# A change to a kernel

A Trainium2 kernel in raw Bass. Each change is traced through the code before it is run; then its result is given, and at the end why.

## The inputs

The reference program's inputs, by name, type and shape:

~~~text
x: float32 [16, 128, 256]
ctx_1024: float32 [16, 128, 256]
g_xattn: float32 [2]
g_ffn: float32 [2]
L0_xattn_Wq: float32 [256, 256]
L0_xattn_bq: float32 [256]
L0_xattn_Wk: float32 [256, 256]
L0_xattn_bk: float32 [256]
L0_xattn_Wv: float32 [256, 256]
L0_xattn_bv: float32 [256]
L0_xattn_Wo: float32 [256, 256]
L0_xattn_bo: float32 [256]
L0_ffn_shared_w1: float32 [512, 256]
L0_ffn_shared_w2: float32 [256, 512]
L0_ffn_expert_w1: float32 [8, 512, 256]
L0_ffn_expert_w2: float32 [8, 256, 512]
L0_ffn_router_w: float32 [8, 256]
L0_ffn_ln_gamma: float32 [256]
L0_ffn_ln_beta: float32 [256]
L1_xattn_gamma_media: float32 [256]
L1_xattn_beta_media: float32 [256]
L1_xattn_gamma_lat: float32 [256]
L1_xattn_beta_lat: float32 [256]
L1_xattn_Wq: float32 [256, 1024]
L1_xattn_bq: float32 [1024]
L1_xattn_Wkv: float32 [256, 2048]
L1_xattn_bkv: float32 [2048]
L1_xattn_Wo: float32 [1024, 256]
L1_xattn_bo: float32 [256]
L1_ffn_proj_w: float32 [8, 256]
L1_ffn_proj_b: float32 [8]
L1_ffn_expert_bias: float32 [8]
L1_ffn_fc1_w: float32 [8, 512, 256]
L1_ffn_fc1_b: float32 [8, 512]
L1_ffn_fc2_w: float32 [8, 256, 512]
L1_ffn_fc2_b: float32 [8, 256]
L1_ffn_sh1_w: float32 [1024, 256]
L1_ffn_sh1_b: float32 [1024]
L1_ffn_sh2_w: float32 [256, 1024]
L1_ffn_sh2_b: float32 [256]
~~~

## The kernel

This version passes the check below. Parts that the changes do not touch are left out, as marked.

~~~python
from contextlib import ExitStack
import concourse.bass as bass
from concourse import mybir
F32 = mybir.dt.float32
F32R = mybir.dt.float32r
BF16 = mybir.dt.bfloat16
I32 = mybir.dt.int32
U32 = mybir.dt.uint32
ALU = mybir.AluOpType
ACT = mybir.ActivationFunctionType
AX = mybir.AxisListType
P = 128
LN_EPS = 1e-5
PARTS3 = ((0, 0), (0, 1), (1, 0))
def at_least(eng, sem, value):
    if isinstance(value, int) and value <= 0:
        return
    eng.wait_ge(sem, value)
# ... lines 19 to 27 left out
    def __init__(self, eng, sem, base=0):
        self.eng, self.sem, self.base, self.n = eng, sem, base, 0
# ... lines 30 to 33 left out
def norm_length(twice):
    return 15 + (twice > 0)
def norm_step(dve, n, stats, mean, rstd, tmp, twice):
    a, b, v = tmp
    n = n if twice > 0 or n < 4 else n + 1
    if n == 0:
        dve.tensor_tensor(mean, stats[:, :, 1], stats[:, :, 4], ALU.add)
        dve.tensor_tensor(a, stats[:, :, 1], stats[:, :, 4], ALU.subtract)
        return dve.tensor_tensor(v, stats[:, :, 2], stats[:, :, 5], ALU.add)
    if n == 1:
        dve.tensor_scalar(mean, mean, 0.5, None, ALU.mult)
        return dve.scalar_tensor_tensor(out=b, in0=a, scalar=0.25, in1=a, op0=ALU.mult, op1=ALU.mult)
    if n == 2:
        return dve.scalar_tensor_tensor(out=v, in0=v, scalar=1.0 / 256, in1=b, op0=ALU.mult, op1=ALU.add)
    if n == 3:
        return dve.tensor_scalar(a if twice > 0 else v, v, LN_EPS, None, ALU.add)
    if n == 4:
        ins = dve.scalar_tensor_tensor(out=v[:, 0:twice], in0=a[:, 0:twice], scalar=LN_EPS, in1=v[:, 0:twice], op0=ALU.mult, op1=ALU.add)
        return dve.tensor_copy(v[:, twice:], a[:, twice:]) if twice < v.shape[1] else ins
    if n == 5:
        return dve.tensor_scalar(a.bitcast(I32), v.bitcast(I32), 1, None, ALU.logical_shift_right)
    if n == 6:
        return dve.tensor_scalar(rstd.bitcast(I32), a.bitcast(I32), -1.0, float(0x5F3759DF), ALU.mult, ALU.add)
    turn = (n - 7) % 3
    if turn == 0:
        return dve.tensor_tensor(a, rstd, rstd, ALU.mult)
    if turn == 1:
        return dve.scalar_tensor_tensor(out=b, in0=a, scalar=-0.5, in1=v, op0=ALU.mult, op1=ALU.mult)
    return dve.scalar_tensor_tensor(out=rstd, in0=b, scalar=1.5, in1=rstd, op0=ALU.add, op1=ALU.mult)
# ... lines 63 to 65 left out
def program(nc, A, out):
    NB, S, D = A["x"].shape
    assert S == P and D == 256
    KD = D // P
    ctx = ExitStack()
    def sb(name, shape, dt=F32, where=ctx, side="left"):
        return where.enter_context(nc.sbuf_tensor(name, shape, dt, side=side))
    def ps(name, shape, dt=F32, where=ctx):
        return where.enter_context(nc.psum_tensor(name, shape, dt))
    def sem(name, where=ctx):
        return where.enter_context(nc.semaphore(name))
    with ctx:
        x_sb = sb("x_sb", [P, NB, D])
        m1 = sorted_tokens(nc, A, NB, D)
        rows = sb("rows", [P, NB, m1["ROW"]])
        ctx_sb = rows[:, :, 0:D]
        ident = sb("ident", [P, P])
        gates = sb("gates", [P, 4])
        mean, rstd, stats = sb("mean", [P, 2 * NB]), sb("rstd", [P, 2 * NB]), sb("stats", [P, 2 * NB, 6])
        nt2 = [sb(f"norm_tmp{i}", [P, 2 * NB]) for i in range(3)]
        (x_mean, c_mean), (x_rstd, c_rstd) = ((t[:, 0:NB], t[:, NB:2 * NB]) for t in (mean, rstd))
        x_stats, c_stats = stats[:, 0:NB, :], stats[:, NB:2 * NB, :]
        nt = [t[:, 0:NB] for t in nt2]
# ... lines 89 to 92 left out
        with ExitStack() as over, ExitStack() as ahead, ExitStack() as early:
            NE, F, _ = A["L0_ffn_expert_w1"].shape
            KF = F // P
            m0 = dict(w1t=sb("m0_w1t", [P, NE + 1, KD, F], F32R, early), w2t=sb("m0_w2t", [P, NE + 1, KF, D], F32R, early),
# ... lines 97 to 100 left out
                      xg=nc.dram_tensor("m0_sorted", ((NB + NE) * P, D), F32, kind="Internal").ap())
# ... lines 102 to 111 left out
def attention_0(nc, A, sb, ps, sem, NB, D, KD, x_sb, ctx_sb, ident, gates, x_mean, x_rstd, c_mean, c_rstd,
                x_stats, c_stats, nt, m0):
    NH = 16
    HD = D // NH
    NG = 4
    NQK, NV = 3, 4
    NE, F = A["L0_ffn_expert_w1"].shape[:2]
    KF = F // P
    NHALF, NRAW = 2 * (NE + 1), 3
    w1t, w2t, s1, s2, ones, zeros, xg = (m0[n] for n in ("w1t", "w2t", "s1", "s2", "ones", "zeros", "xg"))
    with ExitStack() as c:
        W = {n: sb(f"a0_w{n}", [P, KD, D], F32, c) for n in "qkvo"}
        bqk = sb("a0_bqk", [P, 2, KD], F32, c)
        bv, bo = sb("a0_bv", [P, D], F32, c), sb("a0_bo", [P, D], F32, c)
# ... lines 126 to 166 left out
        def steps(do):
# ... lines 168 to 178 left out
        with nc.Block() as block:
            @block.sync
            def _(sp):
# ... lines 182 to 192 left out
                def load_raw(h):
                    e, w, (rows, _) = half(h)
                    at_least(sp, s["tern_done"], h - NRAW + 1)
                    src = A[("L0_ffn_shared_w1", "L0_ffn_shared_w2")[w]] if e == NE else A[("L0_ffn_expert_w1", "L0_ffn_expert_w2")[w]][e]
# ... lines 197 to 218 left out
            def _(pool):
# ... lines 220 to 241 left out
                def below(h):
# ... lines 243 to 245 left out
                    for n in range(rows):
                        own = slice(n * width, (n + 1) * width)
# ... lines 248 to 261 left out
            def _(act):
# ... lines 263 to 306 left out
                def keep(h):
                    e, w, _ = half(h)
                    act.wait_ge(s["turned"], h + 1)
                    dst = w1t[:, e, :, :].rearrange("p k f -> p (k f)") if w == 0 else w2t[:, e, :, :].rearrange("p k f -> p (k f)")
                    act.activation(dst, psQ[:].rearrange("p a m t -> p (a m t)").bitcast(BF16), ACT.Copy).then_inc(s["kept"], 1)
# ... lines 312 to 334 left out
            def _(dve):
                k = Steps(dve, s["dve_steps"])
                def entry(n):
# ... lines 338 to 361 left out
                def normed(i):
# ... lines 363 to 382 left out
                def split(i):
                    dve.wait_ge(s["max_done"], 2 * i + 2)
                    if i == 0:
                        dve.wait_ge(s["zeroed"], 1)
                    at_least(dve, s["nmt_done"], i)
                    dve.tensor_copy(nmw[:, :, 0:NG], nmax[:]).then_inc(s["nm_hi"], 1)
                    dve.wait_ge(s["nm_hi"], i + 1)
                    dve.tensor_tensor(nmw[:, :, NG:2 * NG], nmax[:], nmw[:, :, 0:NG].bitcast(F32), ALU.subtract).then_inc(s["nm_done"], 1)
# ... lines 391 to 416 left out
                def signs(h):
# ... lines 418 to 420 left out
                    for n in range(rows):
                        own = slice(n * width, (n + 1) * width)
# ... lines 423 to 455 left out
            def _(pe):
# ... lines 457 to 487 left out
                def scores(i, ph, less, less_ph):
# ... lines 489 to 500 left out
                    own, other = (2 * ph, 2 * ph + 1), (2 * less_ph, 2 * less_ph + 1)
# ... lines 502 to 522 left out
                def weigh(i):
# ... lines 524 to 528 left out
                    for m in range(2):
                        for par in range(2):
                            for part in range(2):
                                for r in range(NG):
                                    n = 8 * m + 2 * r + par
                                    own = v2[i % NV][:, n // 2, 2 * HD * par:2 * HD * (par + 1)] if part == 0 else ones2[:, par, :]
# ... lines 535 to 597 left out
def mixture_0(nc, A, sb, ps, sem, NB, D, KD, x_sb, ctx_sb, ident, gates, x_mean, x_rstd, c_mean, c_rstd,
              x_stats, c_stats, nt, over, ahead, cleared, m0, both):
    NE = A["L0_ffn_expert_w1"].shape[0]
    F = A["L0_ffn_expert_w1"].shape[1]
    KF = F // P
    NT = NB + NE
    SH = NE
    w1t, w2t, s1, s2, gamma, beta, router, ones, upper, xg = (
        m0[n] for n in ("w1t", "w2t", "s1", "s2", "gamma", "beta", "router", "ones", "upper", "xg"))
    yg = nc.dram_tensor("m0_expert_out", (NT * P, D), F32, kind="Internal").ap()
# ... lines 608 to 613 stand in the diff
        scattered = sem("m0_scattered")
        with ExitStack() as turned:
            hT = [sb(f"m0_hT{n}", [P, KD, NB, P], F32R, turned) for n in ("hi", "lo")]
            token_norms(nc, sb, ps, sem, NB, D, KD, x_sb, ident, x_mean, x_rstd, both, n_sb, hT,
# ... lines 618 to 627 stand in the diff
def token_norms(nc, sb, ps, sem, NB, D, KD, x_sb, ident, x_mean, x_rstd, norms, n_sb, hT,
                logits, router, gamma, beta, NE, tag, twice):
    with ExitStack() as c:
# ... lines 631 to 634 left out
        s = {n: sem(f"{tag}_n_{n}", c) for n in ("steps normed kept turned scaled split scored logits_out".split())}
        with nc.Block() as block:
            @block.vector
            def _(dve):
                k = Steps(dve, s["steps"])
                norm_steps(dve, k, *norms, twice)
                base = k.n
                def norm(i, b, first=False):
                    if not first:
                        dve.wait_ge(s["turned"], i - 1)
                        dve.wait_ge(s["kept"], i - 1)
                    dve.tensor_scalar(n_t[b][:], x_sb[:, i, :], x_mean[:, bass.ds(i, 1)], x_rstd[:, bass.ds(i, 1)],
                                      ALU.subtract, ALU.mult).then_inc(s["normed"], 1)
                def split(i, b):
                    dve.wait_ge(s["scaled"], i + 1)
                    k = Steps(dve, s["steps"], base + i)
                    k.step(dve.tensor_copy(hT[0][:, :, i, :], h[b][:]))
                    dve.tensor_tensor(hT[1][:, :, i, :], h[b][:], hT[0][:, :, i, :].bitcast(F32), ALU.subtract)\
                       .then_inc(s["split"], 1)
# ... lines 654 to 677 left out
                        pool.tensor_copy(n_sb[:, i * 2 + b, 0:D], n_t[b][:]).then_inc(s["kept"], 1)
# ... lines 679 to 742 left out
        after = sb("r0_after", [P, NT, NE], F32, c)
# ... lines 744 to 764 left out
                k = Steps(dve, s["steps"])
# ... lines 766 to 801 left out
def shared_ternary(nc, sb, ps, sem, NB, D, KD, KF, SH, hT, w1t, w2t, s1, s2, gates, x_sb, n_sb, pos, xg, scattered):
    with ExitStack() as c:
        NQ = KF // 2
        PAIRS = NB // 2
# ... lines 806 to 812 left out
        with nc.Block() as block:
# ... lines 814 to 819 left out
            def _(pe):
# ... lines 821 to 830 left out
                def down(i, b):
# ... lines 832 to 865 left out
            def _(dve):
                def split(i, b):
                    at_least(dve, s["down"], (i - 1) * 2)
                    for q in range(NQ):
                        own = slice(2 * q, 2 * q + 2)
                        dve.wait_ge(s["silu"], i * NQ + q + 1)
                        dve.tensor_copy(gs[b][0][:, own, :], g[b][:, own, :]).then_inc(s["g_hi"], 1)
                        dve.wait_ge(s["g_hi"], i * NQ + q + 1)
                        dve.tensor_tensor(gs[b][1][:, own, :], g[b][:, own, :], gs[b][0][:, own, :].bitcast(F32), ALU.subtract)\
# ... lines 875 to 895 stand in the diff
    with ExitStack() as c:
        NIN = 4
# ... lines 898 to 909 left out
        s = {n: sem(f"e0_{n}", c) for n in names}
        x_in, y_out = [sem(f"e0_in{i}", c) for i in range(NIN)], [s["out0"], s["out1"]]
        LAG_UP, LAG_TURN2, LAG_DOWN, LAG_OUT = 2, 4, 6, 7
        def steps(step):
# ... lines 914 to 917 left out
        with nc.Block() as block:
            @block.sync
            def _(sp):
# ... lines 921 to 927 left out
                def load_weights(n):
                    NI = A["L1_xattn_Wq"].shape[1]
                    if n < 2:
                        own = slice(n * NI, (n + 1) * NI)
                        sp.dma_start(weights["kv"][:, :, own], A["L1_xattn_Wkv"].rearrange("(k p) n -> p k n", p=P)[:, :, own])\
                          .then_inc(loaded["kv"], 16)
                    elif n == 2:
# ... lines 935 to 940 stand in the diff
                    if there(t - LAG_OUT):
                        store(t - LAG_OUT)
                    if there(t + NIN - 1):
# ... lines 944 to 949 stand in the diff
                def turn(j):
                    b = j % 2
# ... lines 952 to 956 left out
                def up(j):
                    b = j % 2
                    e = pe.value_load(owner[0:1, j:j + 1], min_val=0, max_val=SH - 1)
                    pe.wait_ge(s["split"], j + 1)
# ... lines 961 to 971 left out
                def down(j):
# ... lines 973 to 1021 left out
            def _(dve):
                def split(j):
                    b = j % 2
                    dve.wait_ge(s["scaled"], j + 1)
                    at_least(dve, s["up"], j - 1)
                    k = Steps(dve, s["steps"], j)
                    k.step(dve.tensor_copy(hs[b][0][:], h[b][:]))
                    dve.tensor_tensor(hs[b][1][:], h[b][:], hs[b][0][:].bitcast(F32), ALU.subtract).then_inc(s["split"], 1)
# ... lines 1030 to 1049 left out
                steps(step)
# ... lines 1051 to 1054 left out
def attention_1(nc, A, sb, ps, sem, NB, D, KD, x_sb, ctx_sb, ident, gates, x_mean, x_rstd, c_mean, c_rstd,
                x_stats, c_stats, nt, ahead, cleared, begun, m1, m):
    DH = 128
    NI = A["L1_xattn_Wq"].shape[1]
    NH = NI // DH
    PAIRS = NB // 2
    scale = float(DH) ** -0.5
# ... lines 1062 to 1070 stand in the diff
        def gather(pool, i):
            pool.indirect_dma_start(results[:, i, :], None, made, bass.IndirectOffsetOnAxis(ap=pos[:, i:i + 1], axis=0)).then_inc(gathered[i], 16)
        def combine(dve, i, combined):
# ... lines 1074 to 1105 stand in the diff
                    for j in range(NH // 2):
                        at_least(pe, s["v_done"], j - 1)
                        for t in range(2):
                            for a in range(KD):
                                cols = slice(NI + (2 * j + t) * DH, NI + (2 * j + t + 1) * DH)
                                ins = pe.transpose(psW[j % 2][:, t, a * P:(a + 1) * P], rawkv[:, a, cols], ident[:])
                        ins.then_inc(s["v_turned"], 1)
                    pe.wait_ge(o_in, 16)
                    for h in range(NH):
                        if h % 2 == 0:
                            pe.wait_ge(s["v_done"], h // 2 + 1)
                        at_least(pe, s["n_lo"], h - 2)
                        for a in range(KD):
                            ins = pe.matmul(psN[h % 3][:, a, :], vT[:, h, a * P:(a + 1) * P], rawo[:, h, :], start=True, stop=True)
                        ins.then_inc(s["n_done"], 1)
                    pe.wait_ge(s["bv_wide"], 1)
                    for h in range(NH):
                        ins = pe.matmul(psB[:], bvw[:, h, :], rawo[:, h, :], start=(h == 0), stop=(h == NH - 1))
                    ins.then_inc(s["b_done"], 1)
                @block.scalar
# ... lines 1126 to 1144 stand in the diff
                    def product(h):
                        dve.wait_ge(s["n_hi"], h + 1)
                        dve.tensor_tensor(nw[1][:, :, h, :], psN[h % 3][:], nw[0][:, :, h, :].bitcast(F32), ALU.subtract)\
                           .then_inc(s["n_lo"], 1)
                    k = Steps(dve, s["steps"])
                    dve.wait_ge(s["q_hi"], 1)
                    dve.scalar_tensor_tensor(out=flat(wq[1]), in0=flat(rawq[:]), scalar=scale, in1=flat(wq[0]).bitcast(F32),
                                             op0=ALU.mult, op1=ALU.subtract)
                    dve.wait_ge(s["k_hi"], 1)
                    dve.tensor_tensor(wk[1], rawkv[:, :, 0:NI], wk[0].bitcast(F32), ALU.subtract)
                    for i in range(READY):
                        combine(dve, i, s["combined"])
                    for i in range(READY):
# ... lines 1158 to 1171 stand in the diff
                    dve.wait_ge(s["b_sum"], 1)
                    dve.tensor_scalar(bo[:], bo[:], gates[:, 1:2], None, ALU.mult)
        ahead.close()
# ... lines 1175 to 1182 stand in the diff
        k_ = [[sb(f"a1_k{n}{i}", [P, 2, 2 * P], F32R, c) for n in ("hi", "lo")] for i in range(2)]
        probs = [sb(f"a1_probs{i}", [P, 2, 2 * P], F32, c) for i in range(2)]
        pT = [[sb(f"a1_pT{n}{i}", [P, 2, 2, 2, P], F32R, c) for n in ("hi", "lo")] for i in range(2)]
        u = [[sb(f"a1_u{n}{i}", [P, KD, 2 * P], F32R, c) for n in ("hi", "lo")] for i in range(2)]
        NU = PAIRS * NH
# ... lines 1188 to 1193 left out
        names = ("centred normed resid kv_turned kv_hi kv_lo tok_hi tok_lo k_done k_hi k_lo q_done q_hi q_lo s_done max_done "
                 "exp_done rsum_done p_done t_done pt_hi pt_lo u_done u_hi u_lo y_done x_done const_done zeroed w1_in w2_in w_hi "
                 "m1_in m1_const stats_done chain combined entered links").split()
        s = {n: sem(f"a1_{n}", c) for n in names}
# ... lines 1198 to 1200 left out
        NORM_AT, TURN_AT, TOKENS_AT = {0: 0, 2: 1}, {3: 0, 5: 1}, {4: 0, 6: 1}
        def coming(n, table):
            h, pair = n % NH, n // NH + 1
            return 2 * pair + table[h] if h in table and n < NU and pair < PAIRS else None
        def turned_before(n):
            return 2 + sum(coming(m, TURN_AT) is not None for m in range(min(n, NU)))
        with nc.Block() as block:
            @block.sync
            def _(sp):
                with nc.allow_non_contiguous_dma(reason="a few hundred small parameters"):
                    for dst, src in ((m["b1"][:], A["L1_ffn_sh1_b"].rearrange("(k p) -> p k", p=P)),
# ... lines 1212 to 1215 left out
                        sp.dma_start(dst, src).then_inc(s["m1_in"], 16)
                TP, RT = CAP // P, 2 * NB // NE
                sp.wait_ge(s["const_done"], 3)
                for e in range(NE):
                    sp.wait_ge(s["k_done"], e * NU // NE + 1)
                    rows = xg[e * CAP:(e + 1) * CAP]
                    with nc.allow_non_contiguous_dma(reason="a few numbers to a slot"):
# ... lines 1223 to 1228 left out
                sp.wait_ge(s["combined"], NB - READY)
                sp.dma_start(raw[0].rearrange("p (k f) -> p k f", k=KD), A["sh1_T"].rearrange("(k p) f -> p k f", p=P)).then_inc(s["w1_in"], 16)
                sp.dma_start(raw[1].rearrange("p (k d) -> p k d", d=D), A["sh2_T"].rearrange("(k p) d -> p k d", p=P)).then_inc(s["w2_in"], 16)
                sp.wait_ge(s["zeroed"], NE * 48)
                sp.wait_ge(s["m1_in"], 80)
# ... lines 1234 to 1240 stand in the diff
                        for m in range(2):
                            ins = pe.transpose(psT[:, a, m, :], kv[b % 2][:, m, a * P:(a + 1) * P], ident[:])
                    ins.then_inc(s["kv_turned"], 1)
                def keys(n):
                    pair, h = divmod(n, NH)
# ... lines 1246 to 1248 left out
                    for m, (a, (x, y)) in enumerate([(a, xy) for a in range(KD) for xy in PARTS3]):
                        ins = pe.matmul(psK[:].rearrange("p b t -> p (b t)"), wk[x][:, a, h * DH:(h + 1) * DH],
# ... lines 1251 to 1321 left out
            def _(act):
                def stage_kv(b):
                    pair, bb = divmod(b, 2)
                    act.wait_ge(s["kv_turned"], b + 1)
                    at_least(act, s["q_done"], (pair - 1) * NH)
                    act.activation(kvT[pair % 2][0][:, :, bb, :, :].rearrange("p a m t -> p a (m t)"),
# ... lines 1328 to 1334 stand in the diff
                    act.wait_ge(s["k_done"], n + 1)
                    at_least(act, s["s_done"], n - 1)
                    act.activation(k_[n % 2][0][:], psK[:], ACT.Identity, bias=bk[:, n % NH:n % NH + 1]).then_inc(s["k_hi"], 1)
                def queries(n):
                    act.wait_ge(s["q_done"], n + 1)
                    act.activation(q[n % 2][0][:], psQ[:], ACT.Identity, bias=bq[:, n % NH:n % NH + 1]).then_inc(s["q_hi"], 1)
# ... lines 1341 to 1346 left out
                def turn(n):
# ... lines 1348 to 1350 left out
                    act.activation(pT[gr % 2][0][:, :, :, hh, :], psT[:], ACT.Copy).then_inc(s["pt_hi"], 1)
# ... lines 1352 to 1355 left out
                def round_weights(w):
                    act.wait_ge(s["w1_in" if w == 0 else "w2_in"], 16)
                    act.wait_ge(s["q_done"], NU)
                    act.activation(m["w1" if w == 0 else "w2"][:, 0, :], raw[w], ACT.Copy).then_inc(s["w_hi"], 1)
# ... lines 1360 to 1362 left out
                for n in range(UNITS):
# ... lines 1364 to 1368 left out
                    if coming(n, TOKENS_AT) is not None:
                        stage_tokens(coming(n, TOKENS_AT))
                    if coming(n, TURN_AT) is not None:
                        stage_kv(coming(n, TURN_AT))
# ... lines 1373 to 1375 left out
                        turn(n - LAG_T)
                    if 0 <= n - NU - 1 < 2:
# ... lines 1378 to 1385 stand in the diff
                pool.affine_select(out=m["upper"][:], in_=m["ones"][:], compare_op=ALU.is_gt, fill=0.0, base=0,
                                   pattern=[[1, P]], channel_multiplier=-1).then_inc(s["m1_const"], 1)
                pool.memset(m["rows"][:, :, D:], 0.0)
                pool.memset(zeros[:], 0.0).then_inc(s["const_done"], 1)
                pool.memset(spare[:], 0).then_inc(s["const_done"], 1)
                pool.wait_ge(s["const_done"], 2)
# ... lines 1392 to 1419 stand in the diff
                    lanes = lambda t: t.rearrange("p a m t -> p a (m t)")
                    dve.tensor_tensor(lanes(kvT[pair % 2][1][:, :, bb, :, :]), lanes(psT[:]),
                                      lanes(kvT[pair % 2][0][:, :, bb, :, :]).bitcast(F32), ALU.subtract).then_inc(s["kv_lo"], 1)
                def keys(n):
                    dve.wait_ge(s["k_hi"], n + 1)
                    dve.scalar_tensor_tensor(out=k_[n % 2][1][:], in0=psK[:], scalar=bk[:, n % NH:n % NH + 1],
                                             in1=k_[n % 2][0][:].bitcast(F32), op0=ALU.add, op1=ALU.subtract).then_inc(s["k_lo"], 1)
                def queries(n):
                    dve.wait_ge(s["q_hi"], n + 1)
                    dve.scalar_tensor_tensor(out=q[n % 2][1][:], in0=psQ[:], scalar=bq[:, n % NH:n % NH + 1],
                                             in1=q[n % 2][0][:].bitcast(F32), op0=ALU.add, op1=ALU.subtract).then_inc(s["q_lo"], 1)
# ... lines 1431 to 1440 left out
                def turn(n):
                    gr, hh = divmod(n, 2)
                    dve.wait_ge(s["pt_hi"], n + 1)
                    dve.tensor_tensor(pT[gr % 2][1][:, :, :, hh, :], psT[:], pT[gr % 2][0][:, :, :, hh, :].bitcast(F32),
                                      ALU.subtract).then_inc(s["pt_lo"], 1)
                def weigh(ch):
                    dve.wait_ge(s["u_hi"], ch + 1)
                    dve.tensor_tensor(u[ch % 2][1][:], psU[ch % 2][:], u[ch % 2][0][:].bitcast(F32), ALU.subtract).then_inc(s["u_lo"], 1)
                def residual(pair):
                    dve.wait_ge(s["y_done"], (pair + 1) * NH)
                    dve.wait_ge(s["resid"], 2 * pair + 2)
                    own = x_sb[:, 2 * pair:2 * pair + 2, :]
                    dve.scalar_tensor_tensor(out=own, in0=psY[:], scalar=gates[:, 1:2], in1=own,
                                             op0=ALU.mult, op1=ALU.add).then_inc(s["x_done"], 1)
                def statistics(pair):
                    dve.wait_ge(s["x_done"], pair + 1)
                    for b in (2 * pair, 2 * pair + 1):
                        ins = dve.bn_stats(x_stats[:, b, :], x_sb[:, b, :])
                    ins.then_inc(s["stats_done"], 1)
                def lower_weights(w):
# ... lines 1461 to 1478 stand in the diff
                    if n == 0:
                        dve.wait_ge(s["stats_done"], PAIRS - 1)
                    else:
                        dve.wait_ge(s["chain"], n)
                    norm_step(dve, n, *before).then_inc(s["chain"], 1)
# ... lines 1484 to 1491 stand in the diff
                    if n < NU:
                        keys(n)
                    if 0 <= n - LAG_S < NU:
                        maximum(n - LAG_S)
# ... lines 1496 to 1502 stand in the diff
                        normalize(n - LAG_S)
# ... lines 1504 to 1506 left out
                        turn(n - LAG_T)
# ... lines 1508 to 1519 stand in the diff
                    if n in (NU, NU + 1, NU + 2):
# ... lines 1521 to 1526 left out
def sorted_tokens(nc, A, NB, D):
    NE = A["fc1_T"].shape[0]
    NTOK, ROW = NB * P, D + 16
    CAP = -(-(-(-NTOK * 2 // NE) * 5) // 4)
    NSLOT = NE * CAP
    return dict(NE=NE, CAP=CAP, ROW=ROW, xg=nc.dram_tensor("m1_sorted", (NSLOT + 2 * NTOK, ROW), F32, kind="Internal").ap(),
                yg=nc.dram_tensor("m1_results", (2 * NTOK + NSLOT, D), F32, kind="Internal").ap())
def feed_forward_1(nc, A, sb, ps, sem, NB, D, KD, x_sb, ident, gates, x_stats, x_mean, x_rstd, nt, m1, m, out):
    NE, CAP, ROW, xg, yg = (m1[n] for n in ("NE", "CAP", "ROW", "xg", "yg"))
    F, KS = A["fc1_T"].shape[2], A["sh1_T"].shape[1] // P
    NTOK, NSLOT = NB * P, NE * CAP
    PAIRS, NQ, KF, NT, HALF = NB // 2, KS // 2, F // P, CAP // P, CAP // 2
    NC, NG, NY, NI = 2 * KF, 4, 4, 4
    assert CAP % P == 0 and HALF <= 512 and KD * F == KF * D and NQ == NG
    rows_sb, b2s, ones, upper, b1, proj, pb, eb = (m[n] for n in ("rows", "b2s", "ones", "upper", "b1", "proj", "pb", "eb"))
    with ExitStack() as c:
# ... lines 1543 to 1577 left out
        marks, tot, pre0, pre1, rank, hots, own = (sb(f"r1_{n}", [P, 2, NB, NE], F32, c)
                                                   for n in "marks tot pre0 pre1 rank hots own".split())
        kept, least = sb("r1_kept", [P, NB, NE], F32, c), sb("r1_least", [P, NB, NE], F32, c)
        ws, wk = sb("r1_ws", [P, 2, NB], F32, c), sb("r1_wk", [P, 2, NB], F32, c)
# ... lines 1582 to 1612 left out
        PG = NB // GROUPS
# ... lines 1614 to 1632 left out
        with nc.Block() as block:
            @block.sync
            def _(sp):
# ... lines 1636 to 1645 left out
                def load_results(n):
                    done = (NE - 1 + n) * NT
                    for b in range(NY):
                        sp.wait_ge(y_out[b], (done + NY - 1 - b) // NY * 16)
                    dst = rows_sb[:, :, 0:D] if n == 0 else results[:]
                    for j in range(GROUPS):
                        own = slice(j * PG, (j + 1) * PG)
# ... lines 1653 to 1680 left out
                for j in range(GROUPS):
                    own = slice(j * PG, (j + 1) * PG)
# ... lines 1683 to 1686 left out
            def _(pe):
# ... lines 1688 to 1698 left out
                def down(i, j):
# ... lines 1700 to 1864 left out
            def _(pool):
                def tag(n, h):
                    own = slice(h * NB // 2, (h + 1) * NB // 2)
# ... lines 1868 to 1903 left out
                done = 0
# ... lines 1905 to 1918 left out
            def _(dve):
                k = Steps(dve, s["steps"])
                def split(i, q):
                    dve.wait_ge(s["g_hi"], i * NQ + q + 1)
                    dve.tensor_tensor(gs[i % 2][1][:, 2 * q:2 * q + 2, :], g[q % 2], gs[i % 2][0][:, 2 * q:2 * q + 2, :].bitcast(F32),
                                      ALU.subtract).then_inc(s["g_lo"], 1)
                def keep(i, j):
                    n = 2 * i + j
                    dve.wait_ge(s["down"], n + 1)
                    dve.scalar_tensor_tensor(out=x_sb[:, n, :], in0=psY[j][:, 0, :], scalar=gates[:, 3:4], in1=x_sb[:, n, :],
                                             op0=ALU.mult, op1=ALU.add).then_inc(s["kept"], 1)
# ... lines 1930 to 1934 left out
                def rows_in():
                    steps = norm_length(0)
# ... lines 1937 to 2126 left out
    A = {k[3:]: nc.dram_tensor(k, v.shape, mybir.dt.from_np(v.dtype), kind="ExternalInput").ap() for k, v in arrays.items()}
# ... lines 2128 to 2130 left out
~~~

## The check

Each version is built for the chip and then run in the instruction-level simulator with its race detector on. The run must end, and the outputs must be finite and agree with the reference within bounds. A version can fail by a data race, a semaphore race, a deadlock, NaN or inf, wrong values, a read of memory that it has not written, or a refusal by the build. The simulator fills memory that was never written with NaN and refuses most reads of bytes that still belong to an earlier tile. The race detector takes semaphore waits and drains, with what follows from them, as order. Queue order serves between TensorE's matmuls and transposes, except in the row-tile case below; on another engine it does not order a compute instruction's write after an earlier compute instruction's read, whatever the distance. It also counts as data races, when nothing orders them, two engines on one PSUM bank and 32-partition quadrant, reads included; two matmuls from different row tiles of one tiling mode into one bank and quadrant; and two Pool instructions in which different Q7 cores both read or both write the same 16 partitions, the cores being counted from each operand's start partition. A wait on an engine's compute instruction covers its earlier compute instructions. Most reads of SBUF or PSUM bytes last written under another tensor's name are refused, padding included.

## Change 1, to the kernel above

~~~diff
--- before.py
+++ after.py
@@ -608,6 +608,10 @@
     n_sb = sb("m0_n", [P, NB, D], F32, over, "right")
     prob = sb("m0_prob", [P, NB], F32, over, "right")
     pos = sb("m0_pos", [P, NB], U32, over, "right")
+    NH = A["L1_xattn_bq"].shape[0] // P
+    weights = dict(bq=sb("a1_bq", [P, NH], F32, over, "right"), bk=sb("a1_bk", [P, NH], F32, over, "right"),
+                   bv=sb("a1_bv", [P, NH], F32, over, "right"), bo=sb("a1_bo", [P, D], F32, over, "right"),
+                   gam=sb("a1_gam", [P, 2, D], F32, over, "right"), bet=sb("a1_bet", [P, 2, D], F32, over, "right"))
     with ExitStack() as c:
         logits = sb("m0_logits", [P, NB, NE], F32, c)
         owner = sb("m0_owner", [P, NT], I32, c)
@@ -618,10 +622,10 @@
                         logits, router, gamma, beta, NE, "m0", NB)
             route_top1(nc, sb, ps, sem, NB, NE, NT, D, logits, prob, pos, owner, ones, upper, gates, cleared)
             shared_ternary(nc, sb, ps, sem, NB, D, KD, KF, SH, hT, w1t, w2t, s1, s2, gates, x_sb, n_sb, pos, xg, scattered)
-        weights = dict(q=sb("a1_rawq", [P, KD, A["L1_xattn_Wq"].shape[1]], F32, ahead, "right"),
+        weights.update(q=sb("a1_rawq", [P, KD, A["L1_xattn_Wq"].shape[1]], F32, ahead, "right"),
                        kv=sb("a1_rawkv", [P, KD, A["L1_xattn_Wkv"].shape[1]], F32, ahead, "right"),
                        o=sb("a1_rawo", [P, A["L1_xattn_Wo"].shape[0] // P, D], F32, ahead, "right"))
-        loaded = {n: sem(f"a1w_{n}_in", ahead) for n in weights}
+        loaded = {n: sem(f"a1w_{n}_in", ahead) for n in ("q", "kv", "o", "small")}
         expert_tiles(nc, sb, ps, sem, NB, NT, D, KD, KF, SH, s2, s1, w1t, w2t, gamma, beta, ident, owner,
                      xg, yg, scattered, A, weights, loaded)
     return dict(n_sb=n_sb, prob=prob, pos=pos, yg=yg, weights=weights, loaded=loaded)
@@ -875,21 +879,26 @@
                            .then_inc(s["g_lo"], 1)
                 def keep(i):
                     for j in range(2):
-                        n = 2 * i + j
-                        dve.wait_ge(s["down"], n + 1)
-                        at_least(dve, s["added"], n - 1)
+                        dve.wait_ge(s["down"], i * 2 + j + 1)
+                        at_least(dve, s["added"], i * 2 + j - 1)
                         dve.tensor_tensor(y[j][:], psY[j][:], s2g[:], ALU.mult).then_inc(s["kept"], 1)
                     for j in range(2):
-                        n = 2 * i + j
-                        dve.wait_ge(s["kept"], n + 1)
-                        dve.tensor_tensor(x_sb[:, n, :], x_sb[:, n, :], y[j][:], ALU.add).then_inc(s["added"], 1)
+                        dve.wait_ge(s["kept"], i * 2 + j + 1)
+                        dve.tensor_tensor(x_sb[:, i * 2 + j, :], x_sb[:, i * 2 + j, :], y[j][:], ALU.add).then_inc(s["added"], 1)
                 dve.tensor_scalar(s2g[:], s2[:, SH, :], gates[:, 2:3], None, ALU.mult).then_inc(s["s2g"], 1)
                 dve.wait_ge(s["s2g"], 1)
-                for i in range(PAIRS + 1):
-                    if i < PAIRS:
-                        split(i, i % 2)
-                    if i > 0:
-                        keep(i - 1)
+                split(0, 0)
+                split(1, 1)
+                keep(0)
+                split(2, 0)
+                keep(1)
+                split(3, 1)
+                with dve.Fori(2, PAIRS // 2) as i:
+                    for b in range(2):
+                        keep(i * 2 + b - 2)
+                        split(i * 2 + b, b)
+                for b in range(2):
+                    keep(PAIRS - 2 + b)
 def expert_tiles(nc, sb, ps, sem, NB, NT, D, KD, KF, SH, s2, s1, w1t, w2t, gamma, beta, ident, owner,
                  xg, yg, scattered, A, weights, loaded):
     F = KF * P
@@ -935,6 +944,18 @@
                         sp.dma_start(weights["q"][:], A["L1_xattn_Wq"].rearrange("(k p) n -> p k n", p=P)).then_inc(loaded["q"], 16)
                     else:
                         sp.dma_start(weights["o"][:], A["L1_xattn_Wo"].rearrange("(h p) n -> p h n", p=P)).then_inc(loaded["o"], 16)
+                def load_small():
+                    NI = A["L1_xattn_Wq"].shape[1]
+                    with nc.allow_non_contiguous_dma(reason="a few hundred small parameters"):
+                        for dst, src in ((weights["bq"][:], A["L1_xattn_bq"].rearrange("(h p) -> p h", p=P)),
+                                         (weights["bk"][:], A["L1_xattn_bkv"][0:NI].rearrange("(h p) -> p h", p=P)),
+                                         (weights["bv"][:], A["L1_xattn_bkv"][NI:2 * NI].rearrange("(h p) -> p h", p=P)),
+                                         (weights["bo"][:], A["L1_xattn_bo"].partition_broadcast(P)),
+                                         (weights["gam"][:, 0, :], A["L1_xattn_gamma_media"].partition_broadcast(P)),
+                                         (weights["gam"][:, 1, :], A["L1_xattn_gamma_lat"].partition_broadcast(P)),
+                                         (weights["bet"][:, 0, :], A["L1_xattn_beta_media"].partition_broadcast(P)),
+                                         (weights["bet"][:, 1, :], A["L1_xattn_beta_lat"].partition_broadcast(P))):
+                            sp.dma_start(dst, src).then_inc(loaded["small"], 16)
                 for j in range(NIN - 1):
                     load(j)
                 def step(t):
@@ -944,6 +965,8 @@
                         load(t + NIN - 1)
                     if t in (4, 8, 12, 16):
                         load_weights(t // 4 - 1)
+                    if t == 18:
+                        load_small()
                 steps(step)
             @block.tensor
             def _(pe):
@@ -1062,9 +1085,9 @@
     with ExitStack() as c:
         wq, wk = ([w[:, n, :].rearrange("p (k n) -> p k n", k=KD) for n in range(2)] for w in (m["w1"], m["w2"]))
         nw = [sb(f"a1_nw{n}", [P, KD, NH, D], F32R, c) for n in ("hi", "lo")]
-        bq, bk = sb("a1_bq", [P, NH], F32, c), sb("a1_bk", [P, NH], F32, c)
-        bo = sb("a1_bo", [P, D], F32, c)
-        gam, bet = sb("a1_gam", [P, 2, D], F32, c), sb("a1_bet", [P, 2, D], F32, c)
+        bq, bk, bv, bo, gam, bet = (begun["weights"][n] for n in "bq bk bv bo gam bet".split())
+        centred = sb("a1_centred", [P, 2, D], F32, c)
+        kv = [sb(f"a1_kv{i}", [P, 2, D], F32, c) for i in range(2)]
         results, prob, pos, made = (begun[n] for n in ("n_sb", "prob", "pos", "yg"))
         gathered = [sem(f"e0_gathered{i}") for i in range(NB)]
         READY = 4
@@ -1074,32 +1097,32 @@
             dve.wait_ge(gathered[i], 16)
             dve.scalar_tensor_tensor(out=x_sb[:, i, :], in0=results[:, i, :], scalar=prob[:, i:i + 1],
                                      in1=x_sb[:, i, :], op0=ALU.mult, op1=ALU.add).then_inc(combined, 1)
+        def norm(dve, b, centre, normed):
+            for m_, (src, mean) in enumerate(((ctx_sb, c_mean), (x_sb, x_mean))):
+                ins = dve.scalar_tensor_tensor(out=centred[:, m_, :], in0=src[:, b, :], scalar=mean[:, b:b + 1],
+                                               in1=gam[:, m_, :], op0=ALU.subtract, op1=ALU.mult)
+            ins.then_inc(centre, 1)
+            dve.wait_ge(centre, b + 1)
+            for m_, rstd in enumerate((c_rstd, x_rstd)):
+                ins = dve.scalar_tensor_tensor(out=kv[b % 2][:, m_, :], in0=centred[:, m_, :], scalar=rstd[:, b:b + 1],
+                                               in1=bet[:, m_, :], op0=ALU.mult, op1=ALU.add)
+            ins.then_inc(normed, 1)
+            dve.wait_ge(normed, b + 1)
         with ExitStack() as r:
             rawq, rawkv, rawo = (begun["weights"][n] for n in ("q", "kv", "o"))
             vT = sb("a1_vT", [P, NH, D], F32, r)
-            bv = sb("a1_bv", [P, NH], F32, r)
             bvw = sb("a1_bvw", [P, NH, P], F32, r)
             psW = [ps(f"a1_psW{i}", [P, 2, D], F32, r) for i in range(2)]
             psN = [ps(f"a1_psN{i}", [P, KD, D], F32, r) for i in range(3)]
             psB = ps("a1_psB", [P, D], F32, r)
-            names = "small_in q_hi k_hi steps combined stats_done bv_wide v_turned v_done n_done n_hi n_lo b_done b_sum".split()
+            names = "q_hi k_hi steps combined stats_done bv_wide v_turned v_done n_done n_hi n_lo b_done b_sum centred normed".split()
             s = {n: sem(f"a1w_{n}", r) for n in names}
-            q_in, kv_in, o_in = (begun["loaded"][n] for n in ("q", "kv", "o"))
+            q_in, kv_in, o_in, small_in = (begun["loaded"][n] for n in ("q", "kv", "o", "small"))
             flat = lambda t: t.rearrange("p a n -> p (a n)")
             with nc.Block() as block:
                 @block.sync
                 def _(sp):
-                    with nc.allow_non_contiguous_dma(reason="a few hundred small parameters"):
-                        for dst, src in ((bq[:], A["L1_xattn_bq"].rearrange("(h p) -> p h", p=P)),
-                                         (bk[:], A["L1_xattn_bkv"][0:NI].rearrange("(h p) -> p h", p=P)),
-                                         (bv[:], A["L1_xattn_bkv"][NI:2 * NI].rearrange("(h p) -> p h", p=P)),
-                                         (bo[:], A["L1_xattn_bo"].partition_broadcast(P)),
-                                         (gam[:, 0, :], A["L1_xattn_gamma_media"].partition_broadcast(P)),
-                                         (gam[:, 1, :], A["L1_xattn_gamma_lat"].partition_broadcast(P)),
-                                         (bet[:, 0, :], A["L1_xattn_beta_media"].partition_broadcast(P)),
-                                         (bet[:, 1, :], A["L1_xattn_beta_lat"].partition_broadcast(P))):
-                            sp.dma_start(dst, src).then_inc(s["small_in"], 16)
-                    sp.wait_ge(s["small_in"], 128)
+                    sp.wait_ge(small_in, 128)
                 @block.tensor
                 def _(pe):
                     pe.wait_ge(kv_in, 32)
@@ -1126,19 +1149,19 @@
                 def _(act):
                     act.wait_ge(q_in, 16)
                     act.activation(flat(wq[0]), flat(rawq[:]), ACT.Copy, scale=scale).then_inc(s["q_hi"], 1)
+                    act.wait_ge(kv_in, 32)
+                    act.activation(wk[0], rawkv[:, :, 0:NI], ACT.Copy).then_inc(s["k_hi"], 1)
                     for j in range(NH // 2):
                         act.wait_ge(s["v_turned"], j + 1)
                         act.activation(vT[:, 2 * j:2 * j + 2, :], psW[j % 2][:], ACT.Copy).then_inc(s["v_done"], 1)
-                    act.wait_ge(kv_in, 32)
-                    act.activation(wk[0], rawkv[:, :, 0:NI], ACT.Copy).then_inc(s["k_hi"], 1)
                     for h in range(NH):
                         act.wait_ge(s["n_done"], h + 1)
                         act.activation(nw[0][:, :, h, :], psN[h % 3][:], ACT.Copy).then_inc(s["n_hi"], 1)
                 @block.gpsimd
                 def _(pool):
-                    for i in range(READY):
+                    for i in range(NB):
                         gather(pool, i)
-                    pool.wait_ge(s["small_in"], 128)
+                    pool.wait_ge(small_in, 128)
                     pool.tensor_copy(bvw[:], bv[:].unsqueeze(2).to_broadcast([P, NH, P])).then_inc(s["bv_wide"], 1)
                 @block.vector
                 def _(dve):
@@ -1158,14 +1181,15 @@
                         dve.wait_ge(s["combined"], i + 1)
                         ins = dve.bn_stats(x_stats[:, i, :], x_sb[:, i, :])
                     ins.then_inc(s["stats_done"], 1)
-                    product(0)
                     dve.wait_ge(s["stats_done"], 1)
                     ready = (x_stats[:, 0:READY, :], x_mean[:, 0:READY], x_rstd[:, 0:READY], [t[:, 0:READY] for t in nt], 0)
                     for n in range(norm_length(0)):
                         k.step(norm_step(dve, n, *ready))
-                        if n % 2 == 1 and n // 2 + 1 < NH:
-                            product(n // 2 + 1)
-                    dve.wait_ge(s["small_in"], 128)
+                    dve.wait_ge(small_in, 128)
+                    for b in range(2):
+                        norm(dve, b, s["centred"], s["normed"])
+                    for h in range(NH):
+                        product(h)
                     dve.tensor_scalar(bq[:], bq[:], scale, None, ALU.mult)
                     dve.wait_ge(s["b_done"], 1)
                     dve.tensor_tensor(bo[:], psB[:], bo[:], ALU.add).then_inc(s["b_sum"], 1)
@@ -1175,8 +1199,6 @@
         raw = [results[:].rearrange("p b d -> p (b d)")[:, n * KD * NI:(n + 1) * KD * NI] for n in range(2)]
         NE, CAP, ROW, xg, yg = (m1[n] for n in ("NE", "CAP", "ROW", "xg", "yg"))
         zeros, spare = sb("a1_zeros", [P, D], F32, c), sb("a1_spare", [P, NE * CAP // P, ROW - D], I32, c)
-        centred = sb("a1_centred", [P, 2, D], F32, c)
-        kv = [sb(f"a1_kv{i}", [P, 2, D], F32, c) for i in range(2)]
         tok = [[sb(f"a1_tok{n}{i}", [P, 2, 2, D], F32R, c) for n in ("hi", "lo")] for i in range(2)]
         kvT = [[sb(f"a1_kvT{n}{i}", [P, KD, 2, 2, P], F32R, c) for n in ("hi", "lo")] for i in range(2)]
         q = [[sb(f"a1_q{n}{i}", [P, 2, P], F32R, c) for n in ("hi", "lo")] for i in range(2)]
@@ -1234,7 +1256,7 @@
             @block.tensor
             def _(pe):
                 def turn_kv(b, probs_turned):
-                    pe.wait_ge(s["normed"], b + 1)
+                    at_least(pe, s["normed"], b + 1 if b >= 2 else 0)
                     at_least(pe, s["kv_lo"], b)
                     at_least(pe, s["pt_lo"], probs_turned)
                     for a in range(KD):
@@ -1328,7 +1350,7 @@
                                    psT[:].rearrange("p a m t -> p a (m t)"), ACT.Copy).then_inc(s["kv_hi"], 1)
                 def stage_tokens(b):
                     pair, bb = divmod(b, 2)
-                    act.wait_ge(s["normed"], b + 1)
+                    at_least(act, s["normed"], b + 1 if b >= 2 else 0)
                     at_least(act, s["u_done"], (pair - 1) * NH)
                     act.activation(tok[pair % 2][0][:, bb, :, :], kv[b % 2][:], ACT.Copy).then_inc(s["tok_hi"], 1)
                 def keys(n):
@@ -1378,8 +1400,6 @@
                         round_weights(n - NU - 1)
             @block.gpsimd
             def _(pool):
-                for i in range(READY, NB):
-                    gather(pool, i)
                 recycle(nc, pool, cleared)
                 pool.memset(m["ones"][:], 1.0).then_inc(s["m1_const"], 1)
                 pool.wait_ge(s["m1_const"], 1)
@@ -1392,28 +1412,19 @@
                 pool.iota(spare[:, :, 0], pattern=[[P, NE * CAP // P]], base=2 * NB * P, channel_multiplier=1).then_inc(s["const_done"], 1)
                 for b in range(NB):
                     pair, bb = divmod(b, 2)
-                    pool.wait_ge(s["normed"], b + 1)
+                    at_least(pool, s["normed"], b + 1 if b >= 2 else 0)
                     pool.tensor_tensor(x_sb[:, b, :], x_sb[:, b, :], bo[:], ALU.add).then_inc(s["resid"], 1)
                     pool.wait_ge(s["tok_hi"], b + 1)
                     pool.tensor_tensor(tok[pair % 2][1][:, bb, :, :], kv[b % 2][:], tok[pair % 2][0][:, bb, :, :].bitcast(F32),
                                        ALU.subtract).then_inc(s["tok_lo"], 1)
             @block.vector
             def _(dve):
-                def norm(b):
-                    at_least(dve, s["kv_turned"], b - 1)
-                    at_least(dve, s["tok_lo"], b - 1)
-                    at_least(dve, s["normed"], b)
+                def later_norm(b):
+                    dve.wait_ge(s["kv_turned"], b - 1)
+                    dve.wait_ge(s["tok_lo"], b - 1)
                     if b >= READY:
-                        dve.wait_ge(s["links"], norm_length(0))
-                    for m, (src, mean) in enumerate(((ctx_sb, c_mean), (x_sb, x_mean))):
-                        ins = dve.scalar_tensor_tensor(out=centred[:, m, :], in0=src[:, b, :], scalar=mean[:, b:b + 1],
-                                                       in1=gam[:, m, :], op0=ALU.subtract, op1=ALU.mult)
-                    ins.then_inc(s["centred"], 1)
-                    dve.wait_ge(s["centred"], b + 1)
-                    for m, rstd in enumerate((c_rstd, x_rstd)):
-                        ins = dve.scalar_tensor_tensor(out=kv[b % 2][:, m, :], in0=centred[:, m, :], scalar=rstd[:, b:b + 1],
-                                                       in1=bet[:, m, :], op0=ALU.mult, op1=ALU.add)
-                    ins.then_inc(s["normed"], 1)
+                        dve.wait_ge(s["links"], norm_length(0) * (1 if b < SOON else 2))
+                    norm(dve, b, s["centred"], s["normed"])
                 def stage_kv(b):
                     pair, bb = divmod(b, 2)
                     dve.wait_ge(s["kv_hi"], b + 1)
@@ -1461,18 +1472,17 @@
                     dve.wait_ge(s["w_hi"], w + 1)
                     own = m["w1" if w == 0 else "w2"]
                     dve.tensor_tensor(own[:, 1, :], raw[w], own[:, 0, :].bitcast(F32), ALU.subtract)
-                rest = slice(READY, NB)
-                entry = (x_stats[:, rest, :], x_mean[:, rest], x_rstd[:, rest], [t[:, rest] for t in nt], 0)
+                SOON = 8
                 def enter(b):
                     combine(dve, b, s["combined"])
                     dve.wait_ge(s["combined"], b - READY + 1)
                     dve.bn_stats(x_stats[:, b, :], x_sb[:, b, :]).then_inc(s["entered"], 1)
-                def entry_link(n):
+                def entry_link(part, n):
+                    own, done = (slice(READY, SOON), SOON - READY) if part == 0 else (slice(SOON, NB), NB - READY)
                     if n == 0:
-                        dve.wait_ge(s["entered"], NB - READY)
-                    else:
-                        dve.wait_ge(s["links"], n)
-                    norm_step(dve, n, *entry).then_inc(s["links"], 1)
+                        dve.wait_ge(s["entered"], done)
+                    at_least(dve, s["links"], part * norm_length(0) + n)
+                    norm_step(dve, n, x_stats[:, own, :], x_mean[:, own], x_rstd[:, own], [t[:, own] for t in nt], 0).then_inc(s["links"], 1)
                 DONE = NB - 2
                 before = (x_stats[:, 0:DONE, :], x_mean[:, 0:DONE], x_rstd[:, 0:DONE], [t[:, 0:DONE] for t in nt], 0)
                 def chain(n):
@@ -1484,8 +1494,6 @@
                 def row(b):
                     dve.wait_ge(s["chain"], norm_length(0))
                     dve.tensor_scalar(m["rows"][:, b, 0:D], x_sb[:, b, :], x_mean[:, b:b + 1], x_rstd[:, b:b + 1], ALU.subtract, ALU.mult)
-                norm(0)
-                norm(1)
                 stage_kv(0)
                 stage_kv(1)
                 for n in range(UNITS):
@@ -1496,7 +1504,7 @@
                     if n < NU:
                         queries(n)
                     if coming(n, NORM_AT) is not None:
-                        norm(coming(n, NORM_AT))
+                        later_norm(coming(n, NORM_AT))
                     if coming(n, TURN_AT) is not None:
                         stage_kv(coming(n, TURN_AT))
                     if 0 <= n - LAG_S < NU:
@@ -1508,12 +1516,14 @@
                     if n >= NH + LAG_Y - 1 and (n - LAG_Y + 1) % NH == 0:
                         residual((n - LAG_Y + 1) // NH - 1)
                         statistics((n - LAG_Y + 1) // NH - 1)
-                    if n < 4:
-                        for b in range(READY + 3 * n, READY + 3 * n + 3):
-                            enter(b)
-                    elif n < 7:
-                        for step in range((n - 4) * 5, min((n - 3) * 5, norm_length(0))):
-                            entry_link(step)
+                    if 1 <= n < 1 + SOON - READY:
+                        enter(READY + n - 1)
+                    elif SOON <= n < NB:
+                        enter(n)
+                    for part, begin in enumerate((SOON - READY + 1, NB)):
+                        if begin <= n < begin + 3:
+                            for step in range((n - begin) * 5, min((n - begin + 1) * 5, norm_length(0))):
+                                entry_link(part, step)
                     if n in (NU - 3, NU - 2, NU - 1):
                         for step in range((n - NU + 3) * 5, min((n - NU + 4) * 5, norm_length(0))):
                             chain(step)
~~~

### Trace

1. Hunks in diff order.
 - mixture_0: `bq bk bv bo gam bet` become right-side tensors in `over`. `weights.update` adds q, kv and o; `loaded` gets a `small` semaphore.
 - shared_ternary: `keep` is inlined for a register index. The DVE loop becomes a prologue, `Fori(2, PAIRS // 2)` and a tail.
 - expert_tiles: `load_small` issues eight DMAs at `t == 18`.
 - attention_1 head: the small tensors are taken from `begun`. `centred` and `kv` are allocated earlier. A shared `norm(dve, b, centre, normed)` appears.
 - First block: `small_in` is the new semaphore, `centred normed` join the `a1w_` names, all NB gathers are issued here, ACT order changes, `product` calls move, and norms 0 and 1 run here.
 - Second block: waits on `s["normed"]` become `b + 1 if b >= 2 else 0`. The gathers leave, `later_norm` replaces `norm`, and `norm(0)` and `norm(1)` go. `entry_link` is split in two parts at SOON = 8.

2. Sizes. The old loop covered READY + 3n to READY + 3n + 2 for n < 4, so NB = 16 and PAIRS = 8. The old product schedule needs 8 heads: n = 1, 3, ..., 13 gives h = 1..7 plus `product(0)`. So NH = 8 and NU = 64. The moved small tensors take 3 * 32 + 1024 + 2048 + 2048 = 5216 bytes a partition. The total cannot be formed from the printed lines, and the growth is small. `over` holds `n_sb` too, which attention_1 still uses as `results`, so the small tensors outlive both blocks.

3. Does the `Fori` form visit every pair once, in a workable order? By hand: split0, split1, keep0, split2, keep1, split3. At i = 2: keep2, split4, keep3, split5. At i = 3: keep4, split6, keep5, split7. The tail is keep6, keep7. That is the old order exactly. The middle keep(2) waits `down` >= 5 and 6, `added` >= 3 and 4, then `kept` >= 5 and 6. The last keep(7) waits `down` 15 and 16. The register is nonnegative in every expression, and `at_least` passes a non-int on to `wait_ge`. Closed.

4. Are the small parameters written before they are read, under those names? `load_small` issues eight DMAs of 16 each, total 128. Steps run to at least `t` = NT + 6, and NT = 16 + NE, so `t == 18` occurs. Readers wait `small_in` >= 128: SP, Pool before `bvw`, DVE before `norm`. A wait for the full count is a landed transfer, as the Trainium skill's DMA page says. The semaphore lives in `ahead`, which closes after the first block. Closed.

5. All 16 gathers in the first block. `gather` reads `yg` and writes `results[:, i, :]`. Block 0 may already need rows of any expert, so the stores must be complete for the first gather. Each `combine` waits `gathered[i]` >= 16, in whichever block it runs. SP overwrites `raw`, the same bytes, only after `s["combined"]` >= 12. Each of those combines followed its gather. No open access.

6. First-block order. ACT does q_hi, k_hi, v_done 0..3, then n_hi. PE transposes wait `v_done` >= j - 1, and each matmul waits `n_lo` >= h - 2. DVE now runs the whole statistics chain, then the norms, then products 0..7. PE can issue h = 0, 1, 2 and stalls until product(0), while DVE needs nothing further from PE before that product. With three `psN` banks, h = 3 waits `n_lo` >= 1, which orders its overwrite. No cycle.

7. Norms 0 and 1, first block. norm(0): two writes to `centred`, one increment, wait a1w `centred` >= 1; then two writes to `kv[0]`, one increment, wait `normed` >= 1. norm(1): one more increment each, waits for 2 and 2. The reads of `centred` are complete before it is rewritten. The final counts are a1w_centred = 2 and a1w_normed = 2.

8. Which semaphores does the second block use? Its names list still begins `"centred normed resid kv_turned ...` and is built by `s = {n: sem(f"a1_{n}", c) for n in names}`. These are separate semaphores from `sem(f"a1w_{n}", r)`. `later_norm` calls `norm(dve, b, s["centred"], s["normed"])` with the a1_ pair. In the diff, the calls `norm(0)` and `norm(1)` that formerly raised this pair to 2 are removed, and nothing replaces those increments.

9. Run the second block's DVE. `stage_kv(0)` and `stage_kv(1)` need `kv_hi`. PE's turns for b = 0, 1 skip `normed` and read `kv` finished in the earlier block, so these progress. At n = 0, `keys(0)` and `queries(0)` proceed. Then `coming(0, NORM_AT)`: h = 0, pair = 1, result 2 * 1 + 0 = 2. `later_norm(2)` waits `kv_turned` >= 1 and `tok_lo` >= 1. Pool's b = 0 trip gives the latter, since ACT stages tokens 0 without waiting `normed`.

10. Inside norm(2): two writes to `centred`, then `ins.then_inc(centre, 1)` takes a1_centred from 0 to 1. Next is `dve.wait_ge(centre, b + 1)`, that is >= 3. Could another engine supply two? The old `norm` gave all sixteen increments and its waits agreed with them exactly, b + 1 after b + 1 increments. Another increment in an unchanged line would have let that passing wait go early. The only source is DVE's own later norms, all behind this wait. DVE stops for ever.

11. Others behind it. Pool at b = 2 waits a1_normed >= 3, ACT's `stage_tokens(2)` and PE's `turn_kv(2, ...)` the same; the semaphore stays at 0. The offset fault is in both the `centred` and `normed` numbering.

12. Could a hidden line rebase the pair, or a reused hardware semaphore carry 2? Lines 1198 to 1200 are left out and unchanged. The same lines served a version whose count started from zero with b = 0. A start at 2 would have made its first wait, >= 1, empty. The printed lines support zero.

13. Remaining spots. `entry_link` part 0: entries 4..7 come at n = 1..4, links at n = 5, 6, 7. norm(4) at n = 8 waits `links` >= 15, which is reached. Part 1: entries 8..15 at n = 8..15, links at 16..18, total 30. norm(8) comes at n = 24. `combined` reaches 12. These are sound but lie beyond the stop.

14. Weighing. The loop rewrite, DMA move, gathers and product reordering close. The wait for 3 on a semaphore holding 1 is met on every schedule, early in the second block of attention_1, and no race was found ahead of it. The forecast is a hang.

Verdict before the run: it deadlocks (chance of passing: 4 in 100).

### Result

The version deadlocked.

~~~text
DeadlockException: Deadlock detected!
simulate(): machine quiescent with 35 timeline(s) still parked — deadlock:
  core 0 I-12652: parked on SemWait { wait: SyncWait { sync_type: semaphore, id: 246, ant_name: Some("a1_max_done"), wait_mode: sem_ge_imm, wait_value: Some(1), wait_reg: None }, receive_overhead_ns: 8 }
  core 0 I-13698: parked on SemWait { wait: SyncWait { sync_type: semaphore, id: 232, ant_name: Some("a1_normed"), wait_mode: sem_ge_imm, wait_value: Some(3), wait_reg: None }, receive_overhead_ns: 35 }
[cut]
~~~

## Trying a fix

Steps 8 to 11 found this fault. The printed wait for `a1_normed` >= 3 is one of step 11's followers; norm(2)'s own wait on `a1_centred` is not in the cut message. The shared `norm` and three consumers need numbering relative to block entry.

~~~diff
--- before.py
+++ after.py
@@ -1098,15 +1098,15 @@
             dve.scalar_tensor_tensor(out=x_sb[:, i, :], in0=results[:, i, :], scalar=prob[:, i:i + 1],
                                      in1=x_sb[:, i, :], op0=ALU.mult, op1=ALU.add).then_inc(combined, 1)
-        def norm(dve, b, centre, normed):
+        def norm(dve, b, centre, normed, earlier=0):
             for m_, (src, mean) in enumerate(((ctx_sb, c_mean), (x_sb, x_mean))):
                 ins = dve.scalar_tensor_tensor(out=centred[:, m_, :], in0=src[:, b, :], scalar=mean[:, b:b + 1],
                                                in1=gam[:, m_, :], op0=ALU.subtract, op1=ALU.mult)
             ins.then_inc(centre, 1)
-            dve.wait_ge(centre, b + 1)
+            dve.wait_ge(centre, b - earlier + 1)
             for m_, rstd in enumerate((c_rstd, x_rstd)):
                 ins = dve.scalar_tensor_tensor(out=kv[b % 2][:, m_, :], in0=centred[:, m_, :], scalar=rstd[:, b:b + 1],
                                                in1=bet[:, m_, :], op0=ALU.mult, op1=ALU.add)
             ins.then_inc(normed, 1)
-            dve.wait_ge(normed, b + 1)
+            dve.wait_ge(normed, b - earlier + 1)
         with ExitStack() as r:
             rawq, rawkv, rawo = (begun["weights"][n] for n in ("q", "kv", "o"))
@@ -1257,5 +1257,5 @@
             def _(pe):
                 def turn_kv(b, probs_turned):
-                    at_least(pe, s["normed"], b + 1 if b >= 2 else 0)
+                    at_least(pe, s["normed"], b - 1)
                     at_least(pe, s["kv_lo"], b)
                     at_least(pe, s["pt_lo"], probs_turned)
@@ -1351,5 +1351,5 @@
                 def stage_tokens(b):
                     pair, bb = divmod(b, 2)
-                    at_least(act, s["normed"], b + 1 if b >= 2 else 0)
+                    at_least(act, s["normed"], b - 1)
                     at_least(act, s["u_done"], (pair - 1) * NH)
                     act.activation(tok[pair % 2][0][:, bb, :, :], kv[b % 2][:], ACT.Copy).then_inc(s["tok_hi"], 1)
@@ -1413,5 +1413,5 @@
                 for b in range(NB):
                     pair, bb = divmod(b, 2)
-                    at_least(pool, s["normed"], b + 1 if b >= 2 else 0)
+                    at_least(pool, s["normed"], b - 1)
                     pool.tensor_tensor(x_sb[:, b, :], x_sb[:, b, :], bo[:], ALU.add).then_inc(s["resid"], 1)
                     pool.wait_ge(s["tok_hi"], b + 1)
@@ -1425,5 +1425,5 @@
                     if b >= READY:
                         dve.wait_ge(s["links"], norm_length(0) * (1 if b < SOON else 2))
-                    norm(dve, b, s["centred"], s["normed"])
+                    norm(dve, b, s["centred"], s["normed"], 2)
                 def stage_kv(b):
                     pair, bb = divmod(b, 2)
~~~

The second block raises each count once for b = 2 to 15, so b - 1 is exactly the count after norm(b). Blocks 0 and 1 give values of at most 0, which `at_least` skips. No tensor or semaphore is added. The remaining risk is a hidden fault past the old stop: the split links. The printed order supports them, so a pass is likely. Chance of passing: 80 in 100.

The patched version passed the check.

The pass confirms that numbering the second block's waits from its own zero removes the deadlock, and that no later fault of the change fails the check; the patched version was not run on a chip. The patch cures the fault. It adds no wait, and gives up no overlap and no part of the change. The seven edits were run together, so none is proven alone.

## Why change 1 failed

The rule is in the code: a wait can ask for no more than the increments that can come before it, counted on the semaphore that it names. Before the change, `norm(0)` and `norm(1)` ran in the second block on the same pair of semaphores, so `b + 1` was the true count. A chip would hang too (not run); the Trainium skill's page on debugging hangs lists unsatisfiable semaphore waits.

The trace in hindsight. The forecast was right. Steps 8 and 10 decided it: two separate semaphore sets, and a wait for 3 with one increment before it. Step 11 named the kind of wait that the message shows.

The message settles step 12's doubt: the unprinted lines do not lift the `normed` count to 3. Step 4's "Steps run to at least" rests on the left-out body of `steps`, and step 5's "No open access" needs the stores to be complete before the first gather, which rests on left-out lines. The patched version keeps the gathers, the `Fori` loop, the `load_small` placement and the split links of step 13, so its pass clears those for the checker only.

To carry over. When the first trips of a counted loop move to another block whose semaphores are separately created, recount every wait on the later block's semaphore, the producer's own self-waits included, from its new zero. Skipping only the first consumers' waits does not correct the numbers of the rest.
